# A change to a kernel

A Trainium2 kernel in raw Bass. Each change is traced through the code before it is run; then its result is given, and at the end why.

## The inputs

From the reference program:

~~~python
kernel_name = 'mk_perceiver_d2_seqx_r8_442a14'
~~~

The reference program's inputs, by name, type and shape:

~~~text
x: float32 [64, 32, 512]
ctx_4096: float32 [64, 257, 512]
L0_xattn_Wq: float32 [1536, 512]
L0_xattn_Wk: float32 [384, 512]
L0_xattn_Wv: float32 [384, 512]
L0_xattn_Wo: float32 [512, 1536]
L0_attn_wq: float32 [512, 512]
L0_attn_wk: float32 [512, 128]
L0_attn_wv: float32 [512, 128]
L0_attn_wo: float32 [512, 512]
L0_ffn_weight: float32 [512, 512]
L0_ffn_bias: float32 [512]
L0_ffn_lora_A: float32 [3, 16, 512]
L0_ffn_lora_B: float32 [3, 512, 16]
L0_ffn_lora_start_indices: int32 [4]
L1_xattn_conv_w: float32 [1, 2, 7]
L1_xattn_bn_gamma: float32 [1]
L1_xattn_bn_beta: float32 [1]
L1_attn_w_qkv: float32 [768, 512]
L1_attn_b_qkv: float32 [768]
L1_attn_w_o: float32 [512, 256]
L1_attn_b_o: float32 [512]
L1_ffn_W: float32 [512, 512]
L1_ffn_mask: bool [512, 512]
~~~

## The kernel

This version passes the check below. Parts that the changes do not touch are left out, as marked.

~~~python
from contextlib import ExitStack
import numpy as np
import concourse.bass as bass
from concourse import mybir
F32 = mybir.dt.float32
I32 = mybir.dt.int32
U8 = mybir.dt.uint8
ALU = mybir.AluOpType
ACT = mybir.ActivationFunctionType
AX = mybir.AxisListType
P = 128
B, L, D = 64, 32, 512
CTX = 257
DC = D // P
TB = P // L
NT = B // TB
EPS = 1e-5
KVH, G, HD = 4, 4, 96
KW = KVH * HD
NKT = KW // P
S = CTX + L
TAIL = L + 1
PAIR = 2 * TAIL
TAIL_LOADS = 2 + 2 * TB
XSCALE = 1.0 / float(np.sqrt(np.float32(HD)))
TOPK = 20
GONE = -3.0e38
VH = KW // 2
V_FILLS = ((1, 6), (7, 5), (3, 4), (2,))
# ... lines 30 to 32 left out
LANES = 4
AKVH, AG, AD = 8, 4, 16
# ... lines 35 to 44 left out
def build_program(nc, a):
    ctx = ExitStack()
    with ctx:
        def sb(name, shape, dt=F32):
            return ctx.enter_context(nc.sbuf_tensor(name, shape, dt))
        def sem(name):
            return ctx.enter_context(nc.semaphore(name))
        X = sb("X", [P, NT * D])
        mask = sb("mask", [P, DC, B * L], U8)
        ident = sb("ident", [P, P])
        neghalf = sb("neghalf", [P, 1])
# ... lines 56 to 67 left out
        ps = ctx.enter_context(nc.psum_tensor("psLane", [P, LANES, 1024], F32))
# ... lines 69 to 72 left out
def phase_a(nc, a, X, mask, ident, neghalf, x_tile, ps, early, early_in, square_in, n1, qkv_filled):
    ctx = ExitStack()
    with ctx:
        def sb(name, shape, dt=F32):
            return ctx.enter_context(nc.sbuf_tensor(name, shape, dt))
        def sem(name):
            return ctx.enter_context(nc.semaphore(name))
# ... lines 80 to 87 left out
        QT = sb("QT", [HD, KVH, TB, G * L])
        KT = sb("KT", [HD, 2, KVH, S])
# ... lines 90 to 115 left out
        rstd = sb("rstd", [P, 1])
        starts_i = sb("starts_i", [NLR, 4], I32)
        starts = sb("starts", [NLR, 4])
        batches = sb("batches", [NLR, B])
        chosen = sb("chosen", [NLR, 1])
        reached = sb("reached", [NLR, B])
        taps = sb("taps", [P, 2 * TAPS])
        shifted = work[:].rearrange("p c n -> p (c n)")[:, 0:3 * P + TAPS - 1]
        vlast_dram = nc.dram_tensor("vlast_dram", [B, KW], F32, kind="Internal").ap()
        banks = ps[:].rearrange("p u (b n) -> p (u b) n", b=2)
        psKV, psS, psPT, psO, psM = banks[:, 0:2], banks[:, 2:4], banks[:, 4:6], banks[:, 6], banks[:, 7]
        small0 = {"stats": stats[:].unsqueeze(1), "mv": mv[:].unsqueeze(1), "veps": veps[:].unsqueeze(1),
                  "rstd": rstd[:].unsqueeze(1)}
        xn0 = xn[:].unsqueeze(1)
# ... lines 130 to 189 left out
        def _(sp):
            sp.dma_start(ident[:], a["ident"]).then_inc(const_in, 16)
            x_v = X[:].rearrange("p (t d) -> p t d", d=D)
# ... lines 193 to 202 left out
            sp.dma_start(taps[:], a["taps"].rearrange("(o n) -> o n", o=1).to_broadcast([P, 2 * TAPS])).then_inc(table_in, 16)
            sp.dma_start(batches[:], a["batches"]).then_inc(table_in, 16)
            sp.dma_start(chosen[:], a["chosen"]).then_inc(table_in, 16)
            sp.dma_start(starts_i[:], a["starts"].rearrange("(o n) -> o n", o=1).to_broadcast([NLR, 4])).then_inc(table_in, 16)
# ... lines 207 to 210 left out
            sp.dma_start(vlast_dram, O[0:B, :]).then_inc(vlast_out, 16)
            sp.wait_ge(vlast_out, 16)
            def load_tail(t):
                wait(sp, av_done, 16 * t)
                vlast = vlast_dram[bass.ts(t, TB), :].rearrange("(a j) (h n) -> a j h n", a=1, h=2)
                for odd in range(2):
                    at, cols = TAIL * odd, slice(HD * odd, HD * odd + HD)
                    sp.dma_start(Vtail[at:at + 1, :, :, cols], vlast[:, :, :, cols]).then_inc(vtail_in, 16)
                wait(sp, kv_evac, kv(t - 1, 28) + 1)
                for j in range(TB):
                    vlat = Vlat[L * j:L * j + L, :].rearrange("p (h n) -> p h n", h=2)
                    for odd in range(2):
                        at, cols = TAIL * odd + 1, slice(HD * odd, HD * odd + HD)
                        sp.dma_start(Vtail[at:at + L, j, :, cols], vlat[:, :, cols]).then_inc(vtail_in, 16)
            load_tail(0)
            def body(t, first, last):
                if last:
# ... lines 228 to 232 left out
                    sp.wait_ge(v_ready, 4 * B)
                    for k, name in (("w_o", "w_o0"), ("w_ffn", "w_ffn0")):
# ... lines 235 to 243 left out
        def _(pool):
            pool.memset(neghalf[:], -0.5).then_inc(zero_done, 1)
# ... lines 246 to 249 left out
            def rstd_of(t):
                wait(pool, xn_ready, t)
                pool.wait_ge(veps_ready, t + 1)
                pool.tensor_tensor(rstd[:], veps[:], neghalf[:], ALU.pow).then_inc(rstd_ready, 1)
            def next_rstd():
                pool.wait_ge(xn_ready, NT)
                norm_rstd(pool, n1, 0, 0, small0, neghalf)
            def gather_tails(t, j, h):
# ... lines 258 to 261 left out
                pool.tensor_tensor(tails[:, h], own, unit[:].unsqueeze(2).to_broadcast([P, 2, TAIL]), ALU.mult).then_inc(tails_ready, 1)
            def combine_weights():
                block = lambda k, n: WvT[:, 2 * k:2 * k + 2, VH * n:VH * n + VH]
                pool.wait_ge(wv_in, 16)
                pool.tensor_tensor(vweights[:, 0], block(0, 1), block(0, 0), ALU.subtract).then_inc(vweight_step, 1)
                pool.tensor_tensor(vweights[:, 2], block(1, 1), block(0, 1), ALU.subtract).then_inc(vweight_step, 1)
                pool.wait_ge(vweight_step, 2)
                pool.tensor_tensor(vweights[:, 1], block(1, 1), vweights[:, 0], ALU.subtract).then_inc(vweight_step, 1)
                pool.wait_ge(vweight_step, 3)
                pool.tensor_tensor(vweights[:, 3], vweights[:, 1], block(1, 0), ALU.subtract).then_inc(vweight_step, 1)
            def sum_rows(t, j):
# ... lines 273 to 278 left out
                pool.tensor_tensor(vsums[0], rows(1, 0), rows(1, 1), ALU.add).then_inc(vsum_step, 1)
                pool.tensor_tensor(vsums[2], rows(0, 0), rows(1, 0), ALU.subtract).then_inc(vsum_step, 1)
                pool.wait_ge(vsum_step, 4 * b + 2)
                pool.tensor_tensor(vsums[1], vsums[0], rows(0, 0), ALU.subtract).then_inc(vsum_step, 1)
                pool.wait_ge(vsum_step, 4 * b + 3)
                pool.tensor_tensor(vsums[3], rows(0, 1), vsums[1], ALU.subtract).then_inc(vsum_step, 1)
            at = {n: 2 * f + i for f, fill in enumerate(V_FILLS) for i, n in enumerate(fill)}
            product = lambda n: vproducts[:, at[n], :]
# ... lines 287 to 289 left out
            def add_first(t, j):
                b = TB * t + j
                pool.wait_ge(kv_evac, kv(t, 7 * j + 3) + 1)
                pool.tensor_tensor(u2, product(1), product(6), ALU.add).then_inc(vpost_step, 1)
                pool.wait_ge(kv_evac, kv(t, 7 * j + 4) + 1)
                pool.wait_ge(vpost_step, 3 * b + 1)
                pool.tensor_tensor(u3, u2, product(7), ALU.add).then_inc(vpost_step, 1)
                pool.wait_ge(vpost_step, 3 * b + 2)
                pool.tensor_tensor(u4, u2, product(5), ALU.add).then_inc(vpost_step, 1)
                wait(pool, av_done, 4 * b - 4)
                pool.tensor_tensor(v_block(j, 1, 1), u3, product(5), ALU.add).then_inc(v_ready, 1)
            def add_second(t, j):
# ... lines 302 to 304 left out
                pool.tensor_tensor(v_block(j, 0, 1), u4, product(3), ALU.add).then_inc(v_ready, 1)
                pool.tensor_tensor(v_block(j, 1, 0), u3, product(4), ALU.subtract).then_inc(v_ready, 1)
                pool.wait_ge(kv_evac, kv(t, 7 * j + 6) + 1)
                pool.tensor_tensor(v_block(j, 0, 0), product(1), product(2), ALU.add).then_inc(v_ready, 1)
# ... lines 309 to 331 left out
        def _(pe):
# ... lines 333 to 375 left out
            def v_part(t, j, f):
                out = next_bank(t, 7 * j + 3 + f)
                for i, n in enumerate(V_FILLS[f]):
# ... lines 379 to 392 left out
            def turn_probs(t, j, g):
                at = 4 * (TB * t + j) + g
                pe.wait_ge(exp_done, at + 1)
                wait(pe, pt_evac, at - 1)
# ... lines 397 to 442 left out
            for c in range(DC):
                mm = pe.matmul(psS[0:B, 0, 0:KW], clast[:, c, :], WvT[:, c, :], start=(c == 0), stop=(c == DC - 1))
# ... lines 445 to 517 left out
        def _(act):
            def evac_k(t, j, k):
# ... lines 520 to 522 left out
                for g, tile, lo, hi, at in PARTS:
                    if tile == k:
                        ins = act.activation(KT[at:at + hi - lo, j % 2, g, :], psKV[lo:hi, kv_bank(t, 7 * j + k), 0:S],
                                             ACT.Copy)
                ins.then_inc(kv_evac, 1)
# ... lines 528 to 538 left out
            def evac_q(t, k):
# ... lines 540 to 542 left out
                for g, tile, lo, hi, at in PARTS:
                    if tile == k:
                        ins = act.activation(QT[at:at + hi - lo, g].rearrange("p j (r q) -> p r j q", r=G), src[lo:hi],
                                             ACT.Copy)
                ins.then_inc(kv_evac, 1)
            def exps(t, j, h):
# ... lines 549 to 553 left out
                for g in (2 * h, 2 * h + 1):
                    act.activation(probs[:, g, :], psS[:, g % 2, 0:S], ACT.Exp, bias=nmax[:, g:g + 1],
                                   scale=XSCALE, accum_out=rsum[:, j % 2, g:g + 1]).then_inc(exp_done, 1)
            def evac_probs(t, j, g):
                at = 4 * (TB * t + j) + g
                act.wait_ge(pt_filled, at + 1)
                wait(act, av_done, at - 1)
                ins = act.activation(probsT[:, g % 2].rearrange("p a q -> p (a q)"), psPT[:, g % 2, 0:2 * P], ACT.Copy)
                if g % 2:
                    ins = act.activation(probsTail[:, g // 2, :], psPT[0:PAIR, 1, 2 * P:3 * P], ACT.Copy)
                ins.then_inc(pt_evac, 1)
            act.wait_ge(vlast_filled, 1)
            act.activation(O[0:B, :], psS[0:B, 0, 0:KW], ACT.Copy).then_inc(vlast_evac, 1)
# ... lines 567 to 614 left out
        def _(dve):
            def norm_stats(t):
# ... lines 617 to 623 left out
                dve.tensor_scalar(veps[:], mv[:, 1:2], EPS, None, ALU.add).then_inc(veps_ready, 1)
            def norm(t):
                dve.wait_ge(rstd_ready, t + 1)
                wait(dve, m_filled, m_xt(t - 1) + 1 if not (isinstance(t, int) and t == 0) else 0)
                dve.tensor_scalar(xn[:], x_tile(t), mv[:, 0:1], rstd[:, 0:1], ALU.subtract, ALU.mult)\
# ... lines 629 to 643 left out
            def row_max(t, j, h):
# ... lines 645 to 647 left out
                dve.tensor_reduce(rmax[:, 2 * h:2 * h + 2], psS[:, :, 0:S], AX.X, ALU.max).then_inc(rmax_done, 1)
                dve.wait_ge(rmax_done, 2 * b + h + 1)
                wait(dve, exp_done, 4 * b + 2 * h - 2)
                dve.tensor_scalar(nmax[:, 2 * h:2 * h + 2], rmax[:, 2 * h:2 * h + 2], -XSCALE, None, ALU.mult)\
                   .then_inc(nmax_ready, 1)
            def evac_out(t, j):
# ... lines 654 to 660 left out
                dve.tensor_tensor(O[:].rearrange("p (g d) -> p g d", g=KVH),
                                  psO[:, 0:KW].rearrange("p (g d) -> p g d", g=KVH),
                                  rinv[:].unsqueeze(2).to_broadcast([P, KVH, HD]), ALU.mult).then_inc(o_evac, 1)
# ... lines 664 to 667 left out
            def add_projected(t):
                dve.wait_ge(m_filled, m_proj(t) + 1)
                dve.tensor_tensor(x_tile(t), x_tile(t), psM[:], ALU.add).then_inc(m_evac, 1)
            def topk(t, j, step):
                b = TB * t + j
                if step in (1, 2, 3, 4, 5, 7):
                    wait(dve, topk_step, 8 * b + step - 1)
                    if step == 1:
# ... lines 676 to 678 left out
                if step in (1, 3, 5):
                    for c in range(DC):
                        ins = dve.max(top[step // 2][:, c, :], src[:, c, :] if step == 1 else work[:, c, :])
                elif step in (2, 4, 7):
                    picked = {2: top[0], 4: top[1], 7: top_last}[step]
                    for c in range(DC):
                        ins = dve.match_replace(work[:, c, :], picked[:, c, :],
                                                src[:, c, :] if step == 2 else work[:, c, :], GONE)
                elif step == 6:
                    dve.wait_ge(topk_step, 8 * b + 5)
                    ins = dve.tensor_copy(top_last[:, :, 0:4], top[2][:, :, 0:4])
                else:
                    dve.wait_ge(topk_step, 8 * b + 7)
                    ins = dve.tensor_scalar(mask[:, :, bass.ts(b, L)], work[:, :, 0:L], GONE, None, ALU.is_le)
                ins.then_inc(topk_step, 1)
            def choose_adapters():
# ... lines 695 to 698 left out
                for k in range(1, 4):
                    dve.wait_ge(adapter_step, k + 1)
                    dve.scalar_tensor_tensor(out=reached[:], in0=batches[:], scalar=starts[:, k:k + 1], in1=reached[:],
                                             op0=ALU.is_ge, op1=ALU.add).then_inc(adapter_step, 1)
                dve.wait_ge(adapter_step, 5)
                dve.tensor_scalar(adapter[:], reached[:], chosen[:, 0:1], None, ALU.is_equal).then_inc(adapter_step, 1)
            def build_bands():
                band = early["band"]
                for tap in range(TAPS):
                    for ch in range(2):
                        w = taps[:, TAPS * ch + tap:TAPS * ch + tap + 1]
                        src = shifted[:, tap:tap + 3 * P]
                        if tap == 0:
                            ins = dve.tensor_scalar(band[:, ch], src, w, None, ALU.mult)
                        else:
                            dve.wait_ge(band_step, 2 * (tap - 1) + ch + 1)
                            ins = dve.scalar_tensor_tensor(out=band[:, ch], in0=src, scalar=w, in1=band[:, ch],
                                                           op0=ALU.mult, op1=ALU.add)
                        ins.then_inc(band_step, 1)
# ... lines 718 to 728 left out
            def body(t, first, last):
# ... lines 730 to 733 left out
                for j in range(TB):
# ... lines 735 to 753 left out
                    for step in range(5 if j == TB - 1 and last else 3, 9):
                        topk(t, j, step)
            over_tiles(dve, body)
            add_projected(NT - 1)
def phase_rest(nc, a, X, mask, ident, neghalf, x_tile, ps, early, early_in, square_in, n1, qkv_filled):
    ctx = ExitStack()
    with ctx:
        def sb(name, shape, dt=F32):
            return ctx.enter_context(nc.sbuf_tensor(name, shape, dt))
        posT = sb("posT", [P, DC, NT * P])
        Y = sb("Y", [P, DC, 2, 2, B])
        lanes = sb("lanes", [P, LANES, 2, 1024])
        xn = sb("lane_xn", [P, LANES, D])
        xnT = sb("lane_xnT", [P, LANES, DC, P])
        small = {k: sb(f"lane_{k}", [P, LANES, n]) for k, n in
                 (("stats", 6), ("mv", 2), ("veps", 1), ("rstd", 1), ("rmax", 32), ("rinv", 32), ("rsum", 8))}
        ones = sb("ones", [P, P])
        bufs = (posT, Y, lanes, xn, xnT, small, early["jmask"], ones)
        blend = sb("blend", [P, DC, 2, B])
        affine = sb("affine", [P, 2])
        late = {k: sb(f"{k}1", shape, dt) for k, shape, dt in (
            ("w_o", [P, EW // P, D], F32), ("w_ffn", [P, DC, D], F32),
            ("ffn_mask", [P, DC, D], U8), ("b_qk", [P, 4], F32), ("b_v", [P, EW], F32), ("b_o", [P, D], F32),
            ("keep", [P, 2, L], F32))}
        late["w_qkv"] = early["w_qkv"]
        late_in = ctx.enter_context(nc.semaphore("late_in"))
        layer0(nc, a, X, mask, ident, neghalf, x_tile, ps, bufs, early, square_in, n1, qkv_filled, affine, late, late_in)
        mix_gates(nc, neghalf, ps, Y, ones, blend, early["band"], affine, late, late_in)
        layer1(nc, a, X, mask, ident, neghalf, x_tile, ps, bufs, blend, late)
def norm_sems(sem, name):
    return {k: sem(f"{name}_{k}") for k in ("stats", "aggr", "veps", "rstd", "xn", "xt", "xnT")}
def tile_stats(dve, n, t, u, x, small, gate, before):
# ... lines 786 to 792 left out
    dve.tensor_scalar(small["veps"][:, u], small["mv"][:, u, 1:2], EPS, None, ALU.add).then_inc(n["veps"], 1)
def norm_rstd(pool, n, t, u, small, neghalf):
    pool.wait_ge(n["veps"], t + 1)
    pool.tensor_tensor(small["rstd"][:, u], small["veps"][:, u], neghalf[:], ALU.pow).then_inc(n["rstd"], 1)
def norm_rows(dve, n, t, u, x, small, xn):
    dve.wait_ge(n["rstd"], t + 1)
    dve.tensor_scalar(xn[:, u], x, small["mv"][:, u, 0:1], small["rstd"][:, u, 0:1],
                      ALU.subtract, ALU.mult).then_inc(n["xn"], 1)
# ... lines 801 to 804 left out
        mm = pe.matmul(high[:, 0:2 * AKV], xnT[:, c], w_qkv[:, c, AQ:], start=(c == 0), stop=(c == DC - 1))
# ... lines 806 to 809 left out
        mm = pe.transpose(out[:, P * c:P * c + P], xn[:, u, P * c:P * c + P], ident[:])
# ... lines 811 to 820 left out
SLOTS1 = {
    "gate": 0.000, "add_rest": 0.027, "mix": 0.173, "turn_mix": 0.485, "add_mix": 0.614, "stats1": 0.707,
    "rstd1": 0.773, "rows1": 0.929, "bias": 2.451, "turn1": 0.989, "xnT1": 1.045, "qkv": 1.310,
# ... lines 824 to 831 left out
def over_lanes(eng, slots, starts, stages):
    run = list(stages.values())
    slot = [slots[name] for name in stages]
    order = sorted((k + x, k, n) for n, x in enumerate(slot) for k in range(1 - LANES, LANES) if 0 <= k + x < LANES)
    opening, closing = starts
    first = sorted((opening[t] + x, t, n) for n, x in enumerate(slot) for t in range(2 * LANES) if t + x < 2 * LANES)
    last = sorted((closing[t + LANES - NT] + x, t, n) for n, x in enumerate(slot) for t in range(NT - LANES, NT)
                  if t + x >= NT)
    for _, t, n in first:
        run[n](t, t % LANES)
    with eng.Fori(2, NT // LANES) as i:
        for _, k, n in order:
            run[n](LANES * i + k, k % LANES)
    for _, t, n in last:
        run[n](t, t % LANES)
def layer0(nc, a, X, mask, ident, neghalf, x_tile, ps, bufs, early, square_in, n1, qkv_filled, affine, late, late_in):
    posT, Y, lanes, xn, xnT, small, jmask, ones = bufs
    ctx = ExitStack()
    with ctx:
        def sb(name, shape, dt=F32):
            return ctx.enter_context(nc.sbuf_tensor(name, shape, dt))
        def sem(name):
            return ctx.enter_context(nc.semaphore(name))
        w_qkv, w_o, w_ffn, loraA, cos, sin, causal, block16, adapter = (
            early[k] for k in ("w_qkv", "w_o", "w_ffn", "loraA", "cos", "sin", "causal", "block16", "adapter"))
        loraB = sb("loraB", [BIAS_ROW + 1, D])
        lora_t = sb("lora_t", [BIAS_ROW + 1, LANES, P])
        QT = sb("lane_QT", [P, LANES, TB, P])
        Vd = sb("lane_Vd", [P, LANES, AKVH, TB, AD + 1])
# ... lines 861 to 863 left out
        ones_done = sem("l0_ones_done")
# ... lines 865 to 882 left out
        crucial = lambda u: lanes[:, u, 0, 0:D]
        rest = lambda u: lanes[:, u, 0, D:2 * D]
        low = lambda u: ps[:, u, 0:512]
        high = lambda u: ps[:, u, 512:1024]
        block = ctx.enter_context(nc.Block())
        @block.sync
        def _(sp):
            row = lambda x, n: x.rearrange("(o n) -> o n", o=1).to_broadcast([P, n])
# ... lines 891 to 893 left out
            for dst, src in ((affine[:, 0:1], row(a["bn_gamma"], 1)), (affine[:, 1:2], row(a["bn_beta"], 1)),
                             (late["w_ffn"][:], a["w_ffn1"]), (late["ffn_mask"][:], a["ffn_mask"]),
                             (late["w_o"][:], a["w_o1"]), (late["b_qk"][:], a["b_qk1"]),
                             (late["b_v"][:], row(a["b_v1"], EW)), (late["b_o"][:], row(a["b_o1"], D)),
                             (late["keep"][:, 0], a["keep1"]), (late["keep"][:, 1], a["masked1"])):
                sp.dma_start(dst, src).then_inc(late_in, 16)
            sp.wait_ge(s["qkv_filled"], NT)
            sp.dma_start(late["w_qkv"][:], a["w_qkv1"]).then_inc(late_in, 16)
        @block.gpsimd
        def _(pool):
            def clear_v(part, us):
                pool.memset(Vd[:, us], 0.0).then_inc(zero_done, 1)
                pool.wait_ge(zero_done, 1 + part)
                for j in range(TB):
                    wait(pool, ones_done, TB * part + j)
                    pool.memset(Vd[L * j:L * j + L, us, :, j, AD:AD + 1], 1.0).then_inc(ones_done, 1)
                pool.wait_ge(ones_done, TB * (part + 1))
            def clear_rest():
                clear_v(1, slice(1, LANES))
                pool.memset(loraB[0:BIAS_ROW, :], 0.0).then_inc(zero_done, 1)
                pool.wait_ge(zero_done, 3)
                pool.memset(lora_t[0:BIAS_ROW], 0.0).then_inc(zero_done, 1)
# ... lines 916 to 922 stand in the diff
                if isinstance(t, int) and t == 1:
                    clear_rest()
            clear_v(0, slice(0, 1))
            def rope_sum(t, u):
                pool.wait_ge(s["rope_terms"], t + 1)
                pool.tensor_tensor(roped(u), roped(u), terms(u), ALU.add).then_inc(s["roped"], 1)
            def shift(t, u):
                pool.wait_ge(s["max_done"], t + 1)
                v = sm(u).rearrange("p (n k) -> p n k", k=L)
                pool.tensor_tensor(v, v, small["rmax"][:, u].unsqueeze(2).to_broadcast([P, 32, L]), ALU.subtract)\
                    .then_inc(s["s_shifted"], 1)
            def rest_features(t, u):
                pool.wait_ge(s["crucial_ready"], t + 1)
                pool.tensor_tensor(rest(u).rearrange("p (c n) -> p c n", c=DC), posT[:, :, bass.ts(t, P)],
                                   crucial(u).rearrange("p (c n) -> p c n", c=DC), ALU.subtract)\
                    .then_inc(s["rest_ready"], 1)
            over_lanes(pool, SLOTS0, STARTS0, {
                "rstd1": after_first(first_rstd),
                "rope_sum": rope_sum, "shift": shift,
                "rstd2": lambda t, u: norm_rstd(pool, n2, t, u, small, neghalf),
                "rstd3": lambda t, u: norm_rstd(pool, n3, t, u, small, neghalf), "rest": rest_features})
        @block.tensor
        def _(pe):
            def first_turn(t, u):
                wait(pe, n3["xnT"], t - LANES + 1)
                norm_turn(pe, n1, t, u, xn, high(u), ident)
            def qkv(t, u):
                pe.wait_ge(n1["xnT"], t + 1)
                wait(pe, s["ffn_added"], t - LANES + 1)
                self_qkv(pe, low(u), high(u), xnT[:, u], w_qkv).then_inc(s["qkv_filled"], 1)
            def turn_qk(t, u):
                pe.wait_ge(s["roped"], t + 1)
                pe.wait_ge(s["v_spread"], t + 1)
                for n in range(AG + 1):
                    mm = pe.transpose(ps[:, u, P * n:P * n + P], roped(u)[:, P * n:P * n + P], ident[:])
                mm.then_inc(s["qk_turned"], 1)
            def scores(t, u):
                pe.wait_ge(s["qt_ready"], t + 1)
                pe.wait_ge(s["kd_ready"], t + 1)
                for j in range(TB):
                    for a in range(2):
                        lo, at = 64 * a, 512 * a + P * j
                        mm = pe.matmul(ps[:, u, at:at + P], QT[lo:lo + 64, u, j], Kd(u)[lo:lo + 64, j],
                                       start=True, stop=True, tile_position=(lo, 0))
                mm.then_inc(s["s_filled"], 1)
            def turn_probs(t, u):
                pe.wait_ge(s["p_ready"], t + 1)
                for g in range(AKVH):
                    mm = pe.transpose(ps[:, u, P * g:P * g + P], probs(u)[:, P * g:P * g + P], ident[:])
                mm.then_inc(s["pt_filled"], 1)
            def values(t, u):
                pe.wait_ge(s["pt_ready"], t + 1)
                w = TB * (AD + 1)
                for g in range(AKVH):
                    at = 512 * (g // 4) + w * (g % 4)
                    mm = pe.matmul(ps[:, u, at:at + w], pT(u)[:, P * g:P * g + P], Vd[:, u, g], start=True, stop=True)
# ... lines 979 to 989 left out
                    mm = pe.matmul(low(u), OT(u)[:, r], w_o[:, r], start=(r == 0), stop=(r == AG - 1))
                mm.then_inc(s["proj_filled"], 1)
            def lora_down(t, u):
                pe.wait_ge(n2["xnT"], t + 1)
                for c in range(DC):
                    mm = pe.matmul(high(u)[0:NLR, 0:P], loraA[:, c], xnT[:, u, c], start=(c == 0), stop=(c == DC - 1))
                mm.then_inc(s["lora_filled"], 1)
            def ffn(t, u):
                for c in range(DC):
                    pe.matmul(low(u), xnT[:, u, c], w_ffn[:, c], start=(c == 0), stop=False)
            def lora_up(t, u):
                if isinstance(t, int) and t == 0:
                    pe.wait_ge(w_in, 32)
                    pe.wait_ge(zero_done, 5)
                pe.wait_ge(s["lora_ready"], t + 1)
                pe.matmul(low(u), lora_t[:, u], loraB[:], start=False, stop=True).then_inc(s["ffn_filled"], 1)
            over_lanes(pe, SLOTS0, STARTS0, {
                "turn1": after_first(first_turn), "qkv": after_first(qkv), "turn_qk": turn_qk, "scores": scores, "turn_probs": turn_probs,
# ... lines 1008 to 1013 stand in the diff
                def stage(t, u):
                    act.wait_ge(n["xt"], t + 1)
                    act.activation(xnT[:, u].rearrange("p c q -> p (c q)"), high(u), ACT.Copy).then_inc(n["xnT"], 1)
                return stage
            def spread_v(t, u):
                if isinstance(t, int) and t < 2:
                    act.wait_ge(ones_done, TB * (t + 1))
                act.wait_ge(s["rope_terms"], t + 1)
                for j in range(TB):
                    rows = slice(L * j, L * j + L)
                    ins = act.activation(Vd[rows, u, :, j, 0:AD],
                                         high(u)[rows, AKV:2 * AKV].rearrange("p (g d) -> p g d", g=AKVH), ACT.Copy)
                ins.then_inc(s["v_spread"], 1)
            def evac_q(t, u):
                act.wait_ge(s["qk_turned"], t + 1)
                act.activation(QT[:, u].rearrange("p j (r q) -> p r j q", r=AG),
                               low(u).rearrange("p (r j q) -> p r j q", r=AG, j=TB), ACT.Copy).then_inc(s["qt_ready"], 1)
            def exps(t, u):
                act.wait_ge(s["s_shifted"], t + 1)
                for a in range(2):
                    ins = act.activation(probs(u)[:, 512 * a:512 * a + 512].rearrange("p (g j k) -> p j g k", g=4, j=TB),
                                         sm(u)[:, 512 * a:512 * a + 512].rearrange("p (j g k) -> p j g k", j=TB, g=4),
                                         ACT.Exp, scale=ASCALE)
                ins.then_inc(s["p_ready"], 1)
            def evac_pt(t, u):
                act.wait_ge(s["p_ready"], t + 1)
                act.wait_ge(s["pt_filled"], t + 1)
                act.activation(pT(u), ps[:, u, :], ACT.Copy).then_inc(s["pt_ready"], 1)
# ... lines 1042 to 1052 left out
        def _(dve):
# ... lines 1054 to 1059 left out
            def rope(t, u):
                dve.wait_ge(s["qkv_filled"], t + 1)
                wait(dve, s["crucial_reduced"], t - LANES + 1)
                wait(dve, s["rest_reduced"], t - LANES + 1)
                src = ps[:, u, 0:QKH * AD].rearrange("p (n d) -> p n d", d=AD)
                half = AD // 2
                dve.tensor_tensor(terms(u).rearrange("p (n d) -> p n d", d=AD), src,
                                  cos[:].unsqueeze(1).to_broadcast([P, QKH, AD]), ALU.mult)
                dst = roped(u).rearrange("p (n d) -> p n d", d=AD)
                for h in range(2):
                    ins = dve.tensor_tensor(dst[:, :, half * h:half * h + half], src[:, :, half * (1 - h):half * (2 - h)],
                                            sin[:, half * h:half * h + half].unsqueeze(1).to_broadcast([P, QKH, half]),
                                            ALU.mult)
                ins.then_inc(s["rope_terms"], 1)
            def spread_k(t, u):
                dve.wait_ge(s["qk_turned"], t + 1)
                dve.tensor_tensor(Kd(u), high(u)[:, 0:P].rearrange("p (j k) -> p j k", j=TB).unsqueeze(2)
                                  .to_broadcast([P, TB, 4, L]),
                                  block16[:].unsqueeze(1).unsqueeze(3).to_broadcast([P, TB, 4, L]), ALU.mult)\
                    .then_inc(s["kd_ready"], 1)
            def mask_scores(t, u):
                dve.wait_ge(s["s_filled"], t + 1)
                v = sm(u).rearrange("p (n k) -> p n k", k=L)
                dve.tensor_tensor(v, ps[:, u, :].rearrange("p (n k) -> p n k", k=L),
                                  causal[:].unsqueeze(1).to_broadcast([P, 32, L]), ALU.add).then_inc(s["s_masked"], 1)
                dve.wait_ge(s["s_masked"], t + 1)
                dve.tensor_reduce(small["rmax"][:, u], v, AX.X, ALU.max).then_inc(s["max_done"], 1)
            def normalise(t, u):
                dve.wait_ge(s["av_filled"], t + 1)
                src = ps[:, u, :].rearrange("p (a n) -> p a n", a=2)[:, :, 0:4 * TB * (AD + 1)]\
# ... lines 1090 to 1094 left out
                for h in range(2):
                    ins = dve.tensor_tensor(dst[:, h], src[:, h, :, :, 0:AD],
                                            rinv[:, h].unsqueeze(3).to_broadcast([P, 4, TB, AD]), ALU.mult)
                ins.then_inc(s["o_ready"], 1)
            def add_projected(t, u):
                dve.wait_ge(s["proj_filled"], t + 1)
                dve.tensor_tensor(x_tile(t), x_tile(t), low(u), ALU.add).then_inc(s["proj_added"], 1)
            def lora_mask(t, u):
# ... lines 1103 to 1105 left out
                wait(dve, s["ffn_filled"], t - LANES + 1)
                dve.tensor_tensor(lora_t[0:NLR, u].rearrange("p (j q) -> p j q", j=TB),
                                  high(u)[0:NLR, 0:P].rearrange("p (j q) -> p j q", j=TB),
                                  adapter[:, bass.ts(t, TB)].unsqueeze(2).to_broadcast([NLR, TB, L]), ALU.mult)\
                    .then_inc(s["lora_ready"], 1)
            def add_ffn(t, u):
                dve.wait_ge(s["ffn_filled"], t + 1)
                dve.tensor_tensor(x_tile(t), x_tile(t), low(u), ALU.add).then_inc(s["ffn_added"], 1)
            def crucial_features(t, u):
                dve.wait_ge(n3["xnT"], t + 1)
                dve.tensor_tensor(crucial(u).rearrange("p (c n) -> p c n", c=DC), posT[:, :, bass.ts(t, P)],
                                  mask[:, :, bass.ts(t, P)], ALU.mult).then_inc(s["crucial_ready"], 1)
            def reduce_part(which, part, ready, done):
                def stage(t, u):
                    dve.wait_ge(s[ready], t + 1)
                    src = part(u).rearrange("p (c j n) -> p c j n", c=DC, j=TB)
                    for kind, op in ((0, ALU.max), (1, ALU.add)):
                        ins = dve.tensor_reduce(Y[:, :, kind, which, bass.ts(t, TB)], src, AX.X, op)
                    ins.then_inc(s[done], 1)
                return stage
            def before1(t):
                wait(dve, n3["xt"], t - LANES + 1)
            def before2(t):
                dve.wait_ge(s["proj_added"], t + 1)
            def before3(t):
                dve.wait_ge(s["ffn_added"], t + 1)
            over_lanes(dve, SLOTS0, STARTS0, {
                "stats1": after_first(stats(n1, before1)), "rows1": after_first(rows(n1)), "rope": rope, "spread_k": spread_k,
                "mask": mask_scores, "normalise": normalise, "add_proj": add_projected, "stats2": stats(n2, before2),
                "rows2": rows(n2), "lora_mask": lora_mask, "add_ffn": add_ffn, "stats3": stats(n3, before3),
# ... lines 1136 to 1141 stand in the diff
        def sb(name, shape, dt=F32):
            return ctx.enter_context(nc.sbuf_tensor(name, shape, dt))
        def sem(name):
# ... lines 1145 to 1222 stand in the diff
    with ctx:
        def sb(name, shape, dt=F32):
            return ctx.enter_context(nc.sbuf_tensor(name, shape, dt))
        def sem(name):
            return ctx.enter_context(nc.semaphore(name))
        w_qkv, w_o, w_ffn, b_qk, b_v, b_o, keep = (
            late[k] for k in ("w_qkv", "w_o", "w_ffn", "b_qk", "b_v", "b_o", "keep"))
        QK = sb("lane_QK", [P, LANES, 4, P])
        V = sb("lane_V", [P, LANES, EW])
        p = sb("lane_p", [P, LANES, EW])
        gate = sb("gate1", [P, 1])
        n4, n5 = norm_sems(sem, "n4"), norm_sems(sem, "n5")
        names = ("gated", "gate_added", "mixed", "mix_turned", "mix_added", "bias_added", "qkv_filled", "v_ready",
                 "qk_ready", "kd_ready", "s_filled", "s_kept", "s_masked", "max_done", "s_shifted", "p_ready",
                 "sum_done", "rinv_ready", "pd_ready", "pt_filled", "pt_ready", "av_filled", "p_scaled",
                 "ot_ready", "proj_filled", "proj_added", "ffn_filled", "ffn_added")
        s = {k: sem(f"l1_{k}") for k in names}
        out_done = sem("out_done")
        mixed = lambda u: lanes[:, u, 0, 0:D]
# ... lines 1242 to 1245 left out
        low = lambda u: ps[:, u, 0:512]
        high = lambda u: ps[:, u, 512:1024]
        block = ctx.enter_context(nc.Block())
        @block.sync
        def _(sp):
# ... lines 1251 to 1259 left out
        def _(pool):
            def bias_rows(t, u):
                pool.wait_ge(n4["xn"], t + 1)
                pool.tensor_tensor(x_tile(t), x_tile(t), b_o[:], ALU.add).then_inc(s["bias_added"], 1)
            def spread_k(t, u):
                pool.wait_ge(s["qk_ready"], t + 1)
                for half in range(2):
                    ins = pool.tensor_tensor(Kd(u)[:, half], QK[:, u, 2 + half].rearrange("p (j k) -> p j k", j=TB)
                                             .unsqueeze(2).to_broadcast([P, TB, 4, L]),
                                             jmask[:].unsqueeze(1).unsqueeze(3).to_broadcast([P, TB, 4, L]), ALU.mult)
                ins.then_inc(s["kd_ready"], 1)
            def shift(t, u):
                pool.wait_ge(s["max_done"], t + 1)
                v = p[:, u].rearrange("p (h k) -> p h k", h=EH)
                pool.tensor_tensor(v, v, small["rmax"][:, u, 0:EH].unsqueeze(2).to_broadcast([P, EH, L]), ALU.subtract)\
                    .then_inc(s["s_shifted"], 1)
            over_lanes(pool, SLOTS1, STARTS1, {
                "rstd1": lambda t, u: norm_rstd(pool, n4, t, u, small, neghalf),
                "bias": bias_rows, "spread_k": spread_k, "shift": shift,
                "rstd2": lambda t, u: norm_rstd(pool, n5, t, u, small, neghalf)})
        @block.tensor
        def _(pe):
            def turn_mix(t, u):
                pe.wait_ge(s["mixed"], t + 1)
                wait(pe, s["ffn_added"], t - LANES + 1)
# ... lines 1285 to 1304 left out
            def turn_probs(t, u):
                pe.wait_ge(s["pd_ready"], t + 1)
                pe.wait_ge(s["v_ready"], t + 1)
                for h in range(EH):
                    mm = pe.transpose(ps[:, u, P * h:P * h + P], Pd(u)[:, h].rearrange("p j k -> p (j k)"), ident[:])
                mm.then_inc(s["pt_filled"], 1)
            def values(t, u):
                pe.wait_ge(s["pt_ready"], t + 1)
                for h in range(EH):
                    n, at = h // 4, L * (h % 4)
                    mm = pe.matmul(high(u)[at:at + L, P * n:P * n + P], V[:, u, L * h:L * h + L],
                                   pT(u)[:, P * h:P * h + P], start=True, stop=True, tile_position=(0, at))
# ... lines 1317 to 1322 left out
            def ffn(t, u):
                pe.wait_ge(n5["xnT"], t + 1)
                for c in range(DC):
                    mm = pe.matmul(low(u), xnT[:, u, c], w_ffn[:, c], start=(c == 0), stop=(c == DC - 1))
# ... lines 1327 to 1332 left out
        def _(act):
            def evac_xnT(n):
                def stage(t, u):
                    act.wait_ge(n["xt"], t + 1)
                    wait(act, s["ffn_filled"], t - LANES + 1)
                    act.activation(xnT[:, u].rearrange("p c q -> p (c q)"), high(u), ACT.Copy).then_inc(n["xnT"], 1)
                return stage
            def evac_qk(t, u):
                act.wait_ge(s["qkv_filled"], t + 1)
                wait(act, s["kd_ready"], t - LANES + 1)
                for n in range(4):
                    ins = act.activation(QK[:, u, n], low(u)[:, P * n:P * n + P], ACT.Identity, bias=b_qk[:, n:n + 1])
                ins.then_inc(s["qk_ready"], 1)
            def exps(t, u):
                act.wait_ge(s["s_shifted"], t + 1)
                act.activation(p[:, u], p[:, u], ACT.Exp).then_inc(s["p_ready"], 1)
            def evac_pt(t, u):
                act.wait_ge(s["pt_filled"], t + 1)
                wait(act, s["av_filled"], t - LANES + 1)
                act.activation(pT(u), ps[:, u, :], ACT.Copy).then_inc(s["pt_ready"], 1)
# ... lines 1353 to 1358 left out
        def _(dve):
            def gate_crucial(t, u):
                wait(dve, s["pt_filled"], t - LANES + 1)
                v = mixed(u).rearrange("p (c j n) -> p c j n", c=DC, j=TB)
                m = mask[:, :, bass.ts(t, P)].rearrange("p c (j n) -> p c j n", j=TB)
                dve.tensor_tensor(v, m, blend[:, :, 1, bass.ts(t, TB)].unsqueeze(3).to_broadcast([P, DC, TB, L]),
                                  ALU.mult).then_inc(s["gated"], 1)
            def add_rest(t, u):
                dve.wait_ge(s["gated"], t + 1)
                v = mixed(u).rearrange("p (c j n) -> p c j n", c=DC, j=TB)
                dve.tensor_tensor(v, v, blend[:, :, 0, bass.ts(t, TB)].unsqueeze(3).to_broadcast([P, DC, TB, L]),
                                  ALU.add).then_inc(s["gate_added"], 1)
            def mix(t, u):
                dve.wait_ge(s["gate_added"], t + 1)
                v = mixed(u).rearrange("p (c n) -> p c n", c=DC)
                dve.tensor_tensor(v, v, posT[:, :, bass.ts(t, P)], ALU.mult).then_inc(s["mixed"], 1)
            def add_mix(t, u):
                dve.wait_ge(s["mix_turned"], t + 1)
                dve.tensor_tensor(x_tile(t), x_tile(t), low(u), ALU.add).then_inc(s["mix_added"], 1)
            def before4(t):
                dve.wait_ge(s["mix_added"], t + 1)
                wait(dve, n5["xt"], t - LANES + 1)
# ... lines 1381 to 1388 left out
            def evac_v(t, u):
                dve.wait_ge(s["qkv_filled"], t + 1)
                wait(dve, s["av_filled"], t - LANES + 1)
                dve.tensor_tensor(V[:, u], high(u)[:, 0:EW], b_v[:], ALU.add).then_inc(s["v_ready"], 1)
            def mask_scores(t, u):
                dve.wait_ge(s["s_filled"], t + 1)
                v = p[:, u].rearrange("p (h k) -> p h k", h=EH)
                dve.tensor_tensor(v, low(u)[:, 0:EW].rearrange("p (h k) -> p h k", h=EH),
                                  keep[:, 0].unsqueeze(1).to_broadcast([P, EH, L]), ALU.mult).then_inc(s["s_kept"], 1)
                dve.wait_ge(s["s_kept"], t + 1)
                dve.tensor_tensor(v, v, keep[:, 1].unsqueeze(1).to_broadcast([P, EH, L]), ALU.add).then_inc(s["s_masked"], 1)
                dve.wait_ge(s["s_masked"], t + 1)
                dve.tensor_reduce(small["rmax"][:, u, 0:EH], v, AX.X, ALU.max).then_inc(s["max_done"], 1)
            def spread_p(t, u):
                dve.wait_ge(s["p_ready"], t + 1)
                v = p[:, u].rearrange("p (h k) -> p h k", h=EH)
                dve.tensor_reduce(small["rsum"][:, u], v, AX.X, ALU.add).then_inc(s["sum_done"], 1)
# ... lines 1406 to 1408 left out
                dve.tensor_tensor(v, v, small["rinv"][:, u, 0:EH].unsqueeze(2).to_broadcast([P, EH, L]), ALU.mult)\
                    .then_inc(s["p_scaled"], 1)
                dve.wait_ge(s["p_scaled"], t + 1)
                for j in range(TB):
                    ins = dve.tensor_scalar(Pd(u)[:, :, j], v, jmask[:, j:j + 1], None, ALU.mult)
                ins.then_inc(s["pd_ready"], 1)
            def add_projected(t, u):
                dve.wait_ge(s["proj_filled"], t + 1)
                dve.wait_ge(s["bias_added"], t + 1)
                dve.tensor_tensor(x_tile(t), x_tile(t), low(u), ALU.add).then_inc(s["proj_added"], 1)
            def add_ffn(t, u):
                dve.wait_ge(s["ffn_filled"], t + 1)
                dve.tensor_tensor(x_tile(t), x_tile(t), low(u), ALU.add).then_inc(s["ffn_added"], 1)
# ... lines 1422 to 1429 left out
def tables():
# ... lines 1431 to 1436 left out
    out = {
# ... lines 1438 to 1440 left out
        "batches": np.broadcast_to(np.arange(B)[None, :], (NLR, B)), "chosen": (np.arange(NLR)[:, None] // 16) + 2,
# ... lines 1442 to 1444 left out
def lay_out(x, ctx_4096, L0_xattn_Wq, L0_xattn_Wk, L0_xattn_Wv, L0_xattn_Wo, L0_attn_wq, L0_attn_wk, L0_attn_wv,
# ... lines 1446 to 1451 left out
    out["x"] = c(x.reshape(NT, P, D).transpose(1, 0, 2))
    out["ctxT"] = c(ctx_4096.reshape(B, CTX, DC, P).transpose(0, 3, 2, 1))
    out["ctx_last"] = c(ctx_4096[:, CTX - 1, :].reshape(B, DC, P).transpose(2, 1, 0))
# ... lines 1455 to 1463 left out
    out["WoT"] = c(L0_xattn_Wo[:, o_cols].T.reshape(NKT * G, P, D).transpose(1, 0, 2))
# ... lines 1465 to 1472 left out
    out["loraA"] = by_chunks(L0_ffn_lora_A.reshape(NLR, D))
    out["loraB"] = c(L0_ffn_lora_B.transpose(0, 2, 1).reshape(NLR, D))
# ... lines 1475 to 1484 left out
    out["ffn_mask"] = by_chunks(L1_ffn_mask)
    out.update(tables())
    return out
def kernel(**inputs):
# ... lines 1489 to 1494 left out
    a["y"] = nc.dram_tensor("y", (NT, P, D), F32, kind="ExternalOutput").ap()
    build_program(nc, a)
    r = run_bass_kernel_spmd(nc, [{f"in_{k}": v for k, v in arrays.items()}], core_ids=[0])
    return r.results[0]["y"].reshape(B, L, D)
~~~

## The check

Each version is built for the chip and then run in the instruction-level simulator with its race detector on. The run must end, and the outputs must be finite and agree with the reference within bounds. A version can fail by a data race, a semaphore race, a deadlock, NaN or inf, wrong values, a read of memory that it has not written, or a refusal by the build. The simulator fills memory that was never written with NaN and refuses most reads of bytes that still belong to an earlier tile.

## Change 1, to the kernel above

~~~diff
--- before.py
+++ after.py
@@ -916,7 +916,7 @@
                 pool.wait_ge(zero_done, 4)
                 pool.memset(lora_t[BIAS_ROW:BIAS_ROW + 1], 1.0).then_inc(zero_done, 1)
                 pool.wait_ge(zero_done, 5)
-                pool.memset(ones[:], 1.0).then_inc(ones_done, 1)
+                pool.memset(ones[:], -1.0 / (B * D)).then_inc(ones_done, 1)
                 pool.wait_ge(ones_done, 1 + 2 * TB)
             def first_rstd(t, u):
                 norm_rstd(pool, n1, t, u, small, neghalf)
@@ -1008,6 +1008,8 @@
                 "values": values, "turn_out": turn_out, "project": project,
                 "turn2": lambda t, u: norm_turn(pe, n2, t, u, xn, high(u), ident), "lora_down": lora_down, "ffn": ffn,
                 "lora_up": lora_up, "turn3": lambda t, u: norm_turn(pe, n3, t, u, xn, high(u), ident)})
+            pe.wait_ge(ones_done, 1 + 2 * TB)
+            keep_busy(pe, ps[:, LANES - 1], ones, 10)
         @block.scalar
         def _(act):
             def evac_xnT(n):
@@ -1136,6 +1138,9 @@
                 "rows3": rows(n3), "crucial": crucial_features,
                 "reduce_crucial": reduce_part(0, crucial, "crucial_ready", "crucial_reduced"),
                 "reduce_rest": reduce_part(1, rest, "rest_ready", "rest_reduced")})
+def keep_busy(pe, out, ones, n):
+    for _ in range(n):
+        pe.matmul(out[:, 0:P], ones[:], ones[:], start=True, stop=True)
 def mix_gates(nc, neghalf, ps, Y, ones, blend, band, affine, late, late_in):
     ctx = ExitStack()
     with ctx:
@@ -1145,78 +1150,87 @@
             return ctx.enter_context(nc.semaphore(name))
         Z = sb("Z", [P, DC, 2, B])
         sq = sb("sq", [P, DC, 2, B])
-        part = sb("part", [P, 2])
+        part = sb("part", [P, DC, 2])
+        squares = sb("squares", [P, 2])
+        minus_mean = sb("minus_mean", [P, 2])
         moment = sb("moment", [P, 2])
         rstd = sb("mix_rstd", [P, 2])
-        step, mean_step = sem("mix_step"), sem("mean_step")
-        conv_done, sums_done, pow_done = sem("conv_done"), sem("sums_done"), sem("mix_pow_done")
-        sig_done = sem("sig_done")
-        conv = ps[:, 0, 0:DC * 2 * B]
-        sums = ps[:, 1, 0:2]
-        sums2 = ps[:, 2, 0:2]
+        scale = sb("mix_scale", [P, 2])
+        offset = sb("mix_offset", [P, 2])
+        scratch = sb("mix_scratch", [P, 2])
+        means_done, conv_done, part_done, sums_done = sem("means_done"), sem("conv_done"), sem("part_done"), sem("sums_done")
+        mean_ready, squares_done, moment_ready, pow_done = (
+            sem("mean_ready"), sem("squares_done"), sem("moment_ready"), sem("mix_pow_done"))
+        scale_done, offset_step, relu_done, sig_done = sem("scale_done"), sem("offset_step"), sem("relu_done"), sem("sig_done")
+        scratch_done = sem("scratch_done")
+        conv = ps[:, 0:DC, 0:2 * B]
+        by_which = conv.rearrange("p c (w b) -> p w c b", w=2)
+        sums = ps[:, 0, 512:514]
+        sums2 = ps[:, 1, 512:514]
+        idle = ps[:, LANES - 1, 512:1024]
         block = ctx.enter_context(nc.Block())
-        count = float(B * D)
-        by_which = "p c w b -> p w c b"
         @block.tensor
         def _(pe):
-            pe.wait_ge(mean_step, 2)
+            pe.wait_ge(means_done, 2)
             for o in range(DC):
                 pairs = [(i, ch) for i in (o - 1, o, o + 1) if 0 <= i < DC for ch in range(2)]
                 for n, (i, ch) in enumerate(pairs):
                     at = P * (o - i + 1)
-                    mm = pe.matmul(conv[:, 2 * B * o:2 * B * (o + 1)], band[:, ch, at:at + P],
+                    mm = pe.matmul(conv[:, o], band[:, ch, at:at + P],
                                    Y[:, i, ch].rearrange("p w b -> p (w b)"), start=(n == 0), stop=(n == len(pairs) - 1))
-            mm.then_inc(conv_done, 1)
-            pe.wait_ge(step, 2)
-            pe.matmul(sums, ones[:], part[:], start=True, stop=True).then_inc(sums_done, 1)
-            pe.wait_ge(step, 6)
-            pe.matmul(sums2, ones[:], part[:], start=True, stop=True).then_inc(sums_done, 1)
+                mm.then_inc(conv_done, 1)
+            pe.wait_ge(part_done, DC)
+            for o in range(DC):
+                mm = pe.matmul(sums, ones[:], part[:, o], start=(o == 0), stop=(o == DC - 1))
+            mm.then_inc(sums_done, 1)
+            keep_busy(pe, idle, ones, 6)
+            pe.wait_ge(squares_done, 2)
+            pe.matmul(sums2, ones[:], squares[:], start=True, stop=True).then_inc(sums_done, 1)
+            keep_busy(pe, idle, ones, 16)
         @block.gpsimd
         def _(pool):
-            pool.wait_ge(step, 7)
-            for w in range(2):
-                ins = pool.tensor_tensor(rstd[:, w:w + 1], moment[:, w:w + 1], neghalf[:], ALU.pow)
-            ins.then_inc(pow_done, 1)
+            pool.wait_ge(moment_ready, 1)
+            pool.tensor_tensor(rstd[:], moment[:], neghalf[:].to_broadcast([P, 2]), ALU.pow).then_inc(pow_done, 1)
         @block.scalar
         def _(act):
-            act.wait_ge(step, 9)
-            act.activation(Z[:].rearrange("p c w b -> p (c w b)"), Z[:].rearrange("p c w b -> p (c w b)"),
-                           ACT.Sigmoid).then_inc(sig_done, 1)
+            act.activation(scratch[:, 0:1], neghalf[:], ACT.Sigmoid).then_inc(scratch_done, 1)
+            act.wait_ge(mean_ready, 1)
+            for w in range(2):
+                act.activation(sq[:, :, w], by_which[:, w], ACT.Square, bias=minus_mean[:, w:w + 1],
+                               accum_out=squares[:, w:w + 1]).then_inc(squares_done, 1)
+            act.wait_ge(scale_done, 1)
+            act.wait_ge(offset_step, 2)
+            for k, w in enumerate((1, 0)):
+                act.activation(Z[:, :, w], by_which[:, w], ACT.Relu, bias=offset[:, w:w + 1], scale=scale[:, w:w + 1])\
+                    .then_inc(relu_done, 1)
+                act.wait_ge(relu_done, k + 1)
+                act.activation(blend[:, :, 0] if w else Z[:, :, 0], Z[:, :, w], ACT.Sigmoid).then_inc(sig_done, 1)
+            act.wait_ge(scratch_done, 1)
+            act.activation(scratch[:, 1:2], neghalf[:], ACT.Exp).then_inc(scratch_done, 1)
         @block.vector
         def _(dve):
             dve.tensor_scalar(Y[:, :, 1, 0, :], Y[:, :, 1, 0, :], 1.0 / L, float(L / TOPK), ALU.mult, ALU.mult)\
-                .then_inc(mean_step, 1)
+                .then_inc(means_done, 1)
             dve.tensor_scalar(Y[:, :, 1, 1, :], Y[:, :, 1, 1, :], 1.0 / L, float(L / (L - TOPK)), ALU.mult, ALU.mult)\
-                .then_inc(mean_step, 1)
+                .then_inc(means_done, 1)
             dve.wait_ge(late_in, 16 * LATE_LOADS)
-            dve.tensor_tensor(late["w_ffn"][:], late["w_ffn"][:], late["ffn_mask"][:], ALU.mult)
-            dve.wait_ge(conv_done, 1)
-            z = Z[:].rearrange("p c w b -> p (c w b)")
-            dve.tensor_copy(z, conv).then_inc(step, 1)
-            dve.wait_ge(step, 1)
-            dve.tensor_reduce(part[:], Z[:].rearrange(by_which), AX.XY, ALU.add).then_inc(step, 1)
+            for o in range(DC):
+                dve.tensor_tensor(late["w_ffn"][:, o], late["w_ffn"][:, o], late["ffn_mask"][:, o], ALU.mult)
+                dve.wait_ge(conv_done, o + 1)
+                dve.tensor_reduce(part[:, o], conv[:, o].rearrange("p (w b) -> p w b", w=2),
+                                  AX.X, ALU.add).then_inc(part_done, 1)
             dve.wait_ge(sums_done, 1)
-            dve.tensor_scalar(moment[:], sums, 1.0 / count, None, ALU.mult).then_inc(step, 1)
-            dve.wait_ge(step, 3)
-            dve.tensor_tensor(Z[:].rearrange("p c w b -> p c w b"), Z[:],
-                              moment[:].unsqueeze(1).unsqueeze(3).to_broadcast([P, DC, 2, B]), ALU.subtract)\
-                .then_inc(step, 1)
-            dve.wait_ge(step, 4)
-            dve.tensor_tensor(sq[:], Z[:], Z[:], ALU.mult).then_inc(step, 1)
-            dve.wait_ge(step, 5)
-            dve.tensor_reduce(part[:], sq[:].rearrange(by_which), AX.XY, ALU.add).then_inc(step, 1)
+            dve.tensor_scalar(minus_mean[:], sums, 1.0, None, ALU.mult).then_inc(mean_ready, 1)
             dve.wait_ge(sums_done, 2)
-            dve.tensor_scalar(moment[:], sums2, 1.0 / count, EPS, ALU.mult, ALU.add).then_inc(step, 1)
+            dve.tensor_scalar(moment[:], sums2, -1.0, EPS, ALU.mult, ALU.add).then_inc(moment_ready, 1)
             dve.wait_ge(pow_done, 1)
-            dve.tensor_tensor(Z[:], Z[:], rstd[:].unsqueeze(1).unsqueeze(3).to_broadcast([P, DC, 2, B]), ALU.mult)\
-                .then_inc(mean_step, 1)
-            dve.wait_ge(mean_step, 3)
-            dve.tensor_scalar(z, z, affine[:, 0:1], affine[:, 1:2], ALU.mult, ALU.add).then_inc(step, 1)
-            dve.wait_ge(step, 8)
-            dve.tensor_scalar(z, z, 0.0, None, ALU.max).then_inc(step, 1)
-            dve.wait_ge(sig_done, 1)
-            dve.tensor_copy(blend[:, :, 0, :], Z[:, :, 1, :])
-            dve.tensor_tensor(blend[:, :, 1, :], Z[:, :, 0, :], Z[:, :, 1, :], ALU.subtract)
+            dve.tensor_scalar(scale[:], rstd[:], affine[:, 0:1], None, ALU.mult).then_inc(scale_done, 1)
+            dve.wait_ge(scale_done, 1)
+            dve.tensor_tensor(offset[:], minus_mean[:], scale[:], ALU.mult).then_inc(offset_step, 1)
+            dve.wait_ge(offset_step, 1)
+            dve.tensor_scalar(offset[:], offset[:], affine[:, 1:2], None, ALU.add).then_inc(offset_step, 1)
+            dve.wait_ge(sig_done, 2)
+            dve.tensor_tensor(blend[:, :, 1, :], Z[:, :, 0, :], blend[:, :, 0, :], ALU.subtract)
 def layer1(nc, a, X, mask, ident, neghalf, x_tile, ps, bufs, blend, late):
     posT, Y, lanes, xn, xnT, small, jmask, ones = bufs
     ctx = ExitStack()
~~~

### Trace

1. Hunks in order.
- `ones` memset value becomes `-1.0 / (B * D)`, with semaphore `ones_done` unchanged.
- Layer 0's PE queue gains a `ones_done` wait at 9 and ten matmuls into `ps[:, 3]` columns 0:128.
- `keep_busy` is defined.
- `mix_gates` allocations: `part` becomes [P,4,2]; `squares`, `minus_mean`, `scale`, `offset`, `scratch` are new; the semaphores are renamed; `conv` moves to `ps[:, 0:4, 0:128]`, `sums` to `ps[:, 0, 512:514]`, `sums2` to `ps[:, 1, 512:514]`, `idle` to `ps[:, 3, 512:1024]`.
- PE: an increment per `o`, a four-step sum, and 6 and 16 filler matmuls.
- Pool: one `pow` instead of two.
- ACT: Square with `accum_out`, Relu, Sigmoid, and two scratch activations.
- DVE: masking and reducing by chunk, then `minus_mean`, `moment`, `scale`, `offset` and one final subtract.

2. The `ones` value. B*D = 64*512 = 32768, so the value is -2^-15, exact in fp32. The printed readers are the mix matmuls and the filler. `layer1` unpacks the name `ones`, but no printed layer 1 line uses it. Some of its PE lines are left out, so nothing further can be established there.

3. `ones_done` on PE. `clear_v(0)` gives 4, `clear_v(1)` gives 4 more and the memset of `ones` gives 1. The wait `1 + 2 * TB` = 9 is met exactly when all have completed. Pool reaches the memset through `if isinstance(t, int) and t == 1: clear_rest()` and waits there only on its own memsets. There is no cycle with PE's tail, because the new wait stands after every PE stage.

4. Do layer 0's filler writes race with a reader of bank 6 (lane 3, low half)? The last lane 3 tile is t = 15. Its `ffn`/`lora_up` fill low(3), and `add_ffn` reads it and increments `ffn_added` to 16. `before3(15)` waits for 16, then stats3 and rows3 follow, and PE's `turn3` for t = 15 turns the `xn` that rows3 produces. The wait inside `norm_turn` is among the left-out lines, but that transpose consumes `xn`. PE has therefore passed `turn3` only after `add_ffn` finished. The filler follows in program order. ACT may still be evacuating high(3), which is bank 7, while the filler writes bank 6: different banks, no collision. The earlier lane 3 readers of bank 6 (rope, evac_q, mask, evac_pt, normalise, add_projected) precede `add_ffn`.

5. PE write after PE write. Ten matmuls with `start=True, stop=True` overwrite the same 128 columns. The Trainium skill's TensorE page says matmuls start and complete in program order. They use full-array tiles, so the row tile hazard does not arise. 128 fp32 columns fit in one bank.

6. Block boundary. The filler carries no increment. Do later blocks depend on it? Its result is never read. In `mix_gates`, PE writes bank 6 again for `conv[:, 3]` on the same queue after the filler, and the DVE/ACT reads of it wait on the later matmul's increment. That is in order without relying on the block's end.

7. PSUM layout in `mix_gates`. Lane stride is 1024 fp32, two banks. `conv[:, o]` lies in banks 0, 2, 4, 6; `sums` is bank 1, `sums2` bank 3, `idle` bank 7. No two overlap. Clearing by `start` covers a whole bank: each conv group is alone in its bank, and the `sums` group (o = 0..3) is alone in bank 1, with no filler inside the group.

8. Conv and reduce.
- PE waits `means_done` 2, matching two DVE increments that stand before any DVE wait on PE.
- For o = 0, PE gives `conv_done` 1 and DVE waits 1 and reads bank 0 while PE writes bank 2. For o = 2, DVE waits 3 and reads bank 4 while PE may write bank 6. For o = 3, DVE waits 4.
- `conv[:, o].rearrange("p (w b) -> p w b", w=2)` is [P,2,64]; reducing X gives [P,2] = `part[:, o]`. Only one PSUM tensor input is used.
- `part_done` reaches 4 and PE waits `DC` = 4.

9. `sums`. Four accumulating matmuls [P,P]^T x [P,2] give -mean in every partition. `sums_done` is 1. DVE copies it with a factor 1.0 into `minus_mean` and increments `mean_ready`. Meanwhile PE's six fillers write bank 7 while DVE reads bank 1: disjoint.

10. ACT Square. The input `by_which[:, w]` is [P,4,64] over four banks, partition step intact, later strides 1024 and 1. The advanced page of the Trainium skill allows one instruction to read several PSUM banks. The output `sq[:, :, w]` is [P,4,64], a matching shape. `bias=minus_mean[:, w:w+1]` gives (x - mean)^2. Is the accumulator sum taken over both free dims? The Trainium skill's table page says it adds results along the free dim, and every element of the instruction passes through it. `squares[:, w:w+1]` is then the full per-partition sum. Does it need zeroing? `exps` in phase A also writes `rsum` through `accum_out` with no printed clear, and its use as a softmax sum needs a fresh value, so the output is a plain write. ACT's reads follow `conv_done` 4 through `part_done`, `sums_done` and `mean_ready`.

11. Variance. PE waits `squares_done` 2, and both increments are ACT's. `sums2` = -var in bank 3; PE is at the 16 fillers in bank 7 while DVE reads bank 3. `moment` = -1*(-var) + EPS = var + EPS, positive. The skill-documented immediate forms are used.

12. Pool. `moment_ready` 1 orders the read. `neghalf[:].to_broadcast([P, 2])` is a step-0 SBUF operand of the same shape as `moment`. No PSUM operand reaches Pool. `neghalf` was memset in phase A and is never rewritten.

13. DVE `scale` and `offset`. `pow_done` 1 orders `rstd`; `affine` follows `late_in` at the full load count on the same queue. Is DVE's own `minus_mean` write ordered before its read in `offset`? Its completion fires `mean_ready`, ACT's squares wait on that, PE's `sums2` waits on them, and DVE waited `sums_done` 2. `scale_done` 1 covers `scale`; `offset_step` 1 covers the in-place add. `offset` = -mean*scale + beta, so Relu(conv*scale + offset) equals the old affine followed by max 0.

14. ACT tail. It waits `scale_done` 1 and `offset_step` 2, both after the final write. With k = 0, w = 1: Relu to `Z[:, :, 1]`, wait `relu_done` 1, Sigmoid to `blend[:, :, 0]`. With k = 1, w = 0: Relu to `Z[:, :, 0]`, wait 2, Sigmoid in place. DVE waits `sig_done` 2 and forms Z0 - blend0, the former result. `bias` and `scale` are both [P,1] SBUF operands, which ACTIVATE takes. Conv banks are read by ACT alone at that point.

15. Scratch. Sigmoid fills column 0 and Exp column 1 from `neghalf`. The wait on `scratch_done` 1 comes after the only increment that can meet it. Nothing reads the results, and both values are finite.

16. DVE masking. `w_ffn[:, o]` for o = 0..3 covers all DC chunks once, after the late loads. No increment is attached, as for the removed whole-tensor form; the next printed PE reader is in layer 1's block, past this block's end. `blend`'s last write stands in the same position.

17. Space and names. Per partition, `part` grows by 24 bytes and five pairs add 40 bytes; the growth is small. Removed names `step` and `mean_step` have no remaining printed user. The 13 semaphores in `mix_gates` are fewer than the `s` names of layer 1 alone (28).

18. No fault follows from any step. The riskiest new access is the layer 0 filler into bank 6, closed by `dve.wait_ge(s["ffn_added"], t + 1)` in `before3`, through rows3 and `turn3`. The second is the multi-bank Square with `accum_out`, ordered by `act.wait_ge(mean_ready, 1)`. The forecast is a pass, with residual doubt in left-out layer 1 uses of `ones` and in the accumulator form.

Verdict before the run: it passes the check (chance of passing: 88 in 100).

### Result

The version passed the check. It also gave the right result on a Trainium2 chip.

## Why change 1 passed

A near version failed with a data race:

~~~text
PsumBankConflict: PSUM bank conflict (core 0): DVE READ(psLane) and the earlier PE WRITE(psLane) both use PSUM bank 0, partitions 0-31, and nothing orders them: the earlier instruction is PE instruction #5564 and engine DVE is only synchronized with PE instructions through #5554.
Prior Instruction I-6474 :  PE Matmult out=[dt.float32@psLane_set+256:[[4096, 128], [1, 128]]] in=[dt.float32@Y_set+640:[[1024, 128], [1, 128]], dt.float32@band_set+512:[[768, 128], [1, 128]]] start_tensor_calc=False stop_tensor_calc=False tile_size=(128, 128) tile_position=(0, 0) 
[cut]
~~~

From that version to this one:

~~~diff
--- before.py
+++ after.py
@@ -1164,9 +1164,9 @@
         scale_done, offset_step, relu_done, sig_done = sem("scale_done"), sem("offset_step"), sem("relu_done"), sem("sig_done")
         scratch_done = sem("scratch_done")
-        conv = ps[:, 0, 0:DC * 2 * B]
-        by_which = conv.rearrange("p (c w b) -> p w c b", c=DC, w=2)
-        sums = ps[:, 1, 0:2]
-        sums2 = ps[:, 2, 0:2]
-        idle = ps[:, 3]
+        conv = ps[:, 0:DC, 0:2 * B]
+        by_which = conv.rearrange("p c (w b) -> p w c b", w=2)
+        sums = ps[:, 0, 512:514]
+        sums2 = ps[:, 1, 512:514]
+        idle = ps[:, LANES - 1, 512:1024]
         block = ctx.enter_context(nc.Block())
         @block.tensor
@@ -1177,5 +1177,5 @@
                 for n, (i, ch) in enumerate(pairs):
                     at = P * (o - i + 1)
-                    mm = pe.matmul(conv[:, 2 * B * o:2 * B * (o + 1)], band[:, ch, at:at + P],
+                    mm = pe.matmul(conv[:, o], band[:, ch, at:at + P],
                                    Y[:, i, ch].rearrange("p w b -> p (w b)"), start=(n == 0), stop=(n == len(pairs) - 1))
                 mm.then_inc(conv_done, 1)
@@ -1218,5 +1218,5 @@
                 dve.tensor_tensor(late["w_ffn"][:, o], late["w_ffn"][:, o], late["ffn_mask"][:, o], ALU.mult)
                 dve.wait_ge(conv_done, o + 1)
-                dve.tensor_reduce(part[:, o], conv[:, 2 * B * o:2 * B * (o + 1)].rearrange("p (w b) -> p w b", w=2),
+                dve.tensor_reduce(part[:, o], conv[:, o].rearrange("p (w b) -> p w b", w=2),
                                   AX.X, ALU.add).then_inc(part_done, 1)
             dve.wait_ge(sums_done, 1)
~~~

The change lets DVE reduce each conv chunk while PE fills the next. `conv_done` now rises once per `o`, and DVE waits only `conv_done` o + 1. That is safe because `conv = ps[:, 0:DC, 0:2 * B]` puts chunk o in bank 2o (0, 2, 4, 6), so PE's next write is in another bank.

The near version kept `conv = ps[:, 0, 0:DC * 2 * B]`: 4 × 128 = 512 fp32, all of bank 0. Its message names a PE write at `psLane_set+256`, chunk o = 2, against a DVE read of bank 0. Chunks 0 and 1 take 4 and 6 matmuls. `Y_set+640` is i = 2, ch = 1, the fourth matmul of chunk 2. PE #5564 is therefore ten after #5554, likely the last of chunk 0, so the read is likely DVE's reduction of chunk 0, in disjoint columns. The message and the Trainium skill's PSUM page agree: exclusion goes by bank and quadrant, not by address. The old kernel incremented `conv_done` once, after all 20 matmuls.

`sums` (bank 1), `sums2` (bank 3) and `idle` (bank 7) moved because conv now occupies 2, 4 and 6. Filler left in bank 6 could meet ACT's Square read of chunk 3; not run.

The trace in hindsight. The forecast was right. Steps 7 and 8 decided it: they give the four conv banks and walk DVE's read of bank 4 against PE's write of bank 6. Steps 3, 12, 13 and 17 recount correctly: 4 + 4 + 1 = 9, one step-0 operand, ordered `minus_mean`, 24 + 40 bytes and 13 semaphores. Step 4 rests on the wait inside `norm_turn`, which is left out, and step 10 infers the plain write of `accum_out` from `rsum`. Step 16 leans on the block's end. The pass and the correct chip result settle the doubts about the accumulator and the unseen layer 1 uses of `ones` for the runs made.

To carry over. When a change splits one completion increment into one per chunk so that a reader overlaps PE's later writes, compute each chunk's PSUM bank, not its columns, and recheck every other region that shares those banks.
